# GNN node update: edge segment sums, three-layer MLP, layer norm, residual

A Trainium2 kernel in raw Bass, and a series of changes to it. Each change is traced through the code, then its result is given.

The sync queue streams edge features in quads of four 384-edge chunks into the eight-slot `ring`, with one `edges_loaded` semaphore per slot. The tensor engine sums each quad with one-hot matmuls into `part_ps`, the scalar engine copies the sums to `part`, and a second matmul with `place`, built by the pool engine, moves them to their node columns, where the vector engine adds them into `agg`. Interleaved with this, groups of 384 nodes are normalised, passed through three matmul layers, normalised again and added to the node features. A flag computed from the destination spans selects `fast` or `general` on each engine through `branch`. Every ordering between engines is an explicit semaphore wait.

## The inputs

The reference program's inputs, by name, type and shape:

~~~text
x: float32 [12500, 128]
src: int32 [200000]
dst: int32 [200000]
edge_attr_128: float32 [200000, 128]
L0_gnn_W1: float32 [256, 128]
L0_gnn_b1: float32 [128]
L0_gnn_W2: float32 [128, 128]
L0_gnn_b2: float32 [128]
L0_gnn_W3: float32 [128, 128]
L0_gnn_b3: float32 [128]
L0_gnn_ln_w: float32 [128]
L0_gnn_ln_b: float32 [128]
~~~

## The kernel

This version passes the check below. Parts that the changes do not touch are left out, as marked.

~~~python
from contextlib import ExitStack
import numpy as np
import concourse.bass as bass
from concourse import mybir
F32 = mybir.dt.float32
I32 = mybir.dt.int32
ALU = mybir.AluOpType
ACT = mybir.ActivationFunctionType
AX = mybir.AxisListType
P = 128
NODES, EDGES, D = 12500, 200000, 128
EPS = 1e-5
PER = 3
CHUNK = P * PER
WIN = 32
QC = P // WIN
HALF = QC // 2
LANDED = 2 * 16
QUAD = QC * CHUNK
QUADS = EDGES // QUAD
CHUNKS = QUADS * QC
TAIL0 = EDGES - CHUNK
DONE = CHUNKS * CHUNK - TAIL0
OCT = 2 * QC
GROUPS = NODES // CHUNK
LAST = GROUPS
LAST0 = GROUPS * CHUNK
LAST_PER = 2
LAST_N = NODES - LAST0
LAST_P = LAST_N // LAST_PER
LAST_CUT = LAST_P // 16 * 16
LAST_PARTS = ((0, LAST_CUT), (LAST_CUT, LAST_P))
ROWT = -(-(CHUNKS + 1) // P)
LROW = CHUNKS - (ROWT - 1) * P
NCOL = ROWT * P
RING = 8
SLACK = 96
NODES_PER_CHUNK = 24
BANK = 512
WINDOWS = -(-NODES // BANK)
AGG = WINDOWS * BANK
BLOCK = 12
BLOCKS = EDGES // (P * BLOCK)
REST = EDGES - BLOCKS * P * BLOCK
RP = 64
RC = REST // RP
TRIPLES = BLOCKS * BLOCK // 3 + 2
XAHEAD = 3
AHEAD = 6
SPARE = 20
OUT_PARTS = ((0, 48), (48, 96), (96, P))
STEPS = GROUPS - 1
ROUNDS = (STEPS - 3) // 2
STORED_EARLY = 8
WTS = 6 * 16
def gnn_kernel(nc, x, dst, edges, w1, b1, w2, b2, w3, b3, lnw, lnb, out):
    assert GROUPS == 32 and QUADS == 4 * STEPS + AHEAD and LAST_P * LAST_PER == LAST_N and RC * RP == REST
    with ExitStack() as ctx:
        def sb(name, shape, dt=F32):
            return ctx.enter_context(nc.sbuf_tensor(name, shape, dt))
        def sem(name):
            return ctx.enter_context(nc.semaphore(name))
        ring = sb("ring", [P, RING, QC * PER * D])
        agg = sb("agg", [P, AGG])
        xs = sb("xs", [P, GROUPS * CHUNK + LAST_PER * D])
        dst_i = sb("dst_i", [P, ROWT, CHUNK], I32)
        local = sb("local", [P, ROWT * CHUNK])
        local3 = local[:, :].rearrange("p (t k) -> p t k", t=ROWT)
        local_t = sb("local_t", [P, PER, NCOL])
        onehot = sb("onehot", [P, 2, OCT, PER, WIN])
        part = sb("part", [P, 2, D])
        place = sb("place", [P, 2, P])
        iota = sb("iota", [P, BANK])
        ident = sb("ident", [P, P])
        pidx = sb("pidx", [P, 1])
# ... lines 76 to 116 left out
        def bank(name):
            return ctx.enter_context(nc.psum_tensor(name, [P, BANK], F32))
# ... lines 119 to 137 left out
        span_ready = sem("span_ready")
        least_t_done = sem("least_t_done")
        least_row_ready = sem("least_row_ready")
        local_t_done = sem("local_t_done")
        local_t_ready = sem("local_t_ready")
        tail_masked = sem("tail_masked")
        base_ready = sem("base_ready")
        row_at_done = sem("row_at_done")
        row_at_ready = sem("row_at_ready")
        excess_ready = sem("excess_ready")
        excess_t_done = sem("excess_t_done")
        worst_ready = sem("worst_ready")
        flag_ready = sem("flag_ready")
        edges_loaded = [sem(f"edges_loaded{k}") for k in range(RING)]
        onehot_ready = sem("onehot_ready")
        seg_done = sem("seg_done")
        part_copied = sem("part_copied")
        rows_ready = sem("rows_ready")
        place_ready = sem("place_ready")
        placed = sem("placed")
        added = sem("added")
        dve_went_on = sem("dve_went_on")
        pool_went_on = sem("pool_went_on")
        dst2_loaded = sem("dst2_loaded")
        dst2_ready = sem("dst2_ready")
        block_loaded = [sem("block_loaded0"), sem("block_loaded1")]
        rest_loaded = sem("rest_loaded")
        block_done = sem("block_done")
        dense_ready = sem("dense_ready")
        dense_used = sem("dense_used")
        zeros_ready = sem("zeros_ready")
        window_done = sem("window_done")
        window_free = sem("window_free")
        x_stats_done = sem("x_stats_done")
        x_mv_ready = sem("x_mv_ready")
        x_std_ready = sem("x_std_ready")
        x_rstd_done = sem("x_rstd_done")
        x_shift_ready = sem("x_shift_ready")
        h_ready = sem("h_ready")
        h_transposed = sem("h_transposed")
        ht_ready = sem("ht_ready")
        x_biased = sem("x_biased")
        hid1_done = sem("hid1_done")
# ... lines 181 to 194 left out
        def half_of_edges(q, k):
            return edges[bass.ds(q * QUAD + k * (QUAD // 2), QUAD // 2), :].rearrange("(s p j) f -> p s (j f)", p=P, j=PER)
        def ring_slot(k):
            return ring[:, k, :].rearrange("p (s e) -> p s e", s=QC)
        def shape(g):
            return (LAST_P, LAST_PER) if isinstance(g, int) and g == LAST else (P, PER)
        def nth(g):
            return 1 if isinstance(g, int) and g == LAST else g + 2
        def group_rows(t, g):
            rows, per = shape(g)
            return t[bass.ds(g * CHUNK, rows * per), :].rearrange("(p j) f -> p (j f)", j=per)
        def last_rows(t, p0, p1):
            return t[LAST0 + p0 * LAST_PER:LAST0 + p1 * LAST_PER, :].rearrange("(p j) f -> p (j f)", j=LAST_PER)
        def xg(g, j=None):
            rows, per = shape(g)
            if j is None:
                return xs[0:rows, bass.ds(g * CHUNK, per * D)]
            return xs[0:rows, bass.ds(g * CHUNK + j * D, D)]
        def branch(eng, fast, general):
            eng.wait_ge(flag_ready, 1)
            fits = eng.value_load(flag_i[0:1, 0:1])
            with eng.If(fits != 0):
                fast()
            with eng.Else():
                general()
        with nc.Block() as block:
            @block.sync
            def _(sp):
# ... lines 223 to 228 left out
                sp.dma_start(dst_i[LROW:LROW + 1, ROWT - 1, :],
                             dst[TAIL0:EDGES].rearrange("(p k) -> p k", k=CHUNK)).then_inc(dst_loaded, 16)
                def load_x(g, par, before):
                    if not (isinstance(before, int) and before == 0):
                        sp.wait_ge(x_loaded[par], 16 * before)
                    sp.dma_start(xg(g), group_rows(x, g)).then_inc(x_loaded[par], 16)
                def load_quad(q, slot):
                    for k in range(2):
                        sp.dma_start(ring_slot(slot)[:, k * HALF:(k + 1) * HALF, :], half_of_edges(q, k)).then_inc(edges_loaded[slot], 16)
                load_quad(0, 0)
                for p0, p1 in LAST_PARTS:
# ... lines 240 to 246 left out
                def store(g):
                    sp.wait_ge(out_ready, g + 1)
                    sp.dma_start(group_rows(out, g), xg(g)).then_inc(stored, 16)
                def store_last(count):
                    sp.wait_ge(out_ready, count)
                    for p0, p1 in LAST_PARTS:
                        sp.dma_start(last_rows(out, p0, p1), xg(LAST)[p0:p1, :]).then_inc(stored, 16)
                def store_part(g, k):
                    p0, p1 = OUT_PARTS[k]
                    if k == 0:
                        sp.wait_ge(out_ready, g + 1)
                    rows = out[bass.ds(g * CHUNK + p0 * PER, (p1 - p0) * PER), :]
                    sp.dma_start(rows.rearrange("(p j) f -> p (j f)", j=PER),
                                 xs[p0:p1, bass.ds(g * CHUNK, CHUNK)]).then_inc(stored, 16)
                def store_two(g):
                    sp.wait_ge(out_ready, g + 2)
                    sp.dma_start(out[bass.ds(g * CHUNK, 2 * CHUNK), :].rearrange("(g p j) f -> p g (j f)", p=P, j=PER),
                                 xs[:, bass.ds(g * CHUNK, 2 * CHUNK)].rearrange("p (g e) -> p g e", g=2)).then_inc(stored, 16)
                def reload(q, slot):
                    sp.wait_ge(seg_done, q - RING + 1)
                    load_quad(q, slot)
                def fast():
                    for q in range(RING, RING + AHEAD):
                        reload(q, q % RING)
                    def step(i, par, pairs, g=None, parts=()):
                        load_x(i + XAHEAD, (par + XAHEAD) % 2, pairs + (par + XAHEAD) // 2)
                        for k in range(4):
                            reload(4 * i + RING + AHEAD + k, (4 * par + AHEAD + k) % RING)
                            if k in parts:
                                store_part(g, parts[k])
                    step(0, 0, 0)
                    with sp.Fori(0, ROUNDS - STORED_EARLY) as t:
                        step(2 * t + 1, 1, t)
                        step(2 * t + 2, 0, t + 1)
                    with sp.Fori(ROUNDS - STORED_EARLY, ROUNDS) as t:
                        g = t - (ROUNDS - STORED_EARLY)
                        step(2 * t + 1, 1, t, g, {0: 0, 3: 1})
                        step(2 * t + 2, 0, t + 1, g, {2: 2})
                    sp.wait_ge(seg_done, QUADS - RING + 1)
                    tail = QUADS % RING
                    sp.dma_start(ring[:, tail, 0:PER * D],
                                 edges[TAIL0:EDGES, :].rearrange("(p j) f -> p (j f)", j=PER)).then_inc(edges_loaded[tail], 16)
                    pairs = (GROUPS - 2 - STORED_EARLY) // 2
                    for k in range(pairs):
                        store_two(STORED_EARLY + 2 * k)
                    for g in range(STORED_EARLY + 2 * pairs, GROUPS - 1):
                        store(g)
                    store_last(GROUPS)
                    singles = GROUPS - STORED_EARLY - 2 * pairs
                    sp.wait_ge(stored, 16 * (len(OUT_PARTS) * STORED_EARLY + pairs + singles + len(LAST_PARTS)))
                def general():
                    d2 = dst_i[:, :, :].rearrange("p t k -> p (t k)")
                    sp.dma_start(d2[:, 0:BLOCKS * BLOCK].rearrange("p (b c) -> p b c", c=BLOCK),
                                 dst[0:BLOCKS * P * BLOCK].rearrange("(b p c) -> p b c", p=P, c=BLOCK)
                                 ).then_inc(dst2_loaded, 16)
                    sp.dma_start(d2[0:RP, BLOCKS * BLOCK:BLOCKS * BLOCK + RC],
                                 dst[EDGES - REST:EDGES].rearrange("(p c) -> p c", c=RC)).then_inc(dst2_loaded, 16)
                    for k in range(RING):
                        sp.wait_ge(edges_loaded[k], LANDED)
                    sp.dma_start(ring[0:RP, 4, 0:RC * D],
                                 edges[EDGES - REST:EDGES, :].rearrange("(p c) f -> p (c f)", c=RC)).then_inc(rest_loaded, 16)
                    with sp.Fori(0, WINDOWS) as w:
                        with sp.Fori(0, BLOCKS // 2) as b:
                            for par in range(2):
                                sp.wait_ge(block_done, w * BLOCKS + 2 * b + par + 1)
                                sp.dma_start(ring[:, par, :],
                                             edges[bass.ds((2 * b + par) * P * BLOCK, P * BLOCK), :]
                                             .rearrange("(p c) f -> p (c f)", c=BLOCK)).then_inc(block_loaded[par], 16)
                    load_x(XAHEAD, XAHEAD % 2, XAHEAD // 2)
                    with sp.Fori(2, GROUPS // 2) as t:
# ... lines 317 to 324 left out
            def _(pe):
                pe.wait_ge(ident_ready, 1)
                pe.wait_ge(vec_loaded, 3 * 16)
                nc.tensor.matmul(y_ps[:, 0:3 * D], signs[0:1, 0, :], vec_row[0:1, :, :].rearrange("o k f -> o (k f)"),
                                 start=True, stop=True).then_inc(vec_spread, 1)
                pe.wait_ge(least_ready, 1)
                for t in range(ROWT):
# ... lines 332 to 336 left out
                for t in range(ROWT):
                    if t >= len(banks):
                        pe.wait_ge(local_t_ready, t - len(banks) + 1)
                    for j in range(PER):
                        last = nc.tensor.transpose(banks[t % 3][:, j * P:(j + 1) * P], local3[:, t, j::PER], ident[:, :])
# ... lines 342 to 347 left out
                last.then_inc(row_at_done, 1)
                def seg(q, par_q, load_count, oct_ready=None):
                    slot = par_q % RING
                    pe.wait_ge(edges_loaded[slot], load_count)
                    if oct_ready is not None:
                        pe.wait_ge(onehot_ready, oct_ready)
# ... lines 354 to 360 left out
                    last.then_inc(seg_done, 1)
                def put(q, par_q, rows=P, free=True):
                    pe.wait_ge(part_copied, q + 1)
                    pe.wait_ge(place_ready, q + 1)
                    if free:
                        pe.wait_ge(added, q - 1)
                    nc.tensor.matmul(place_ps[par_q % 2][:, 0:P], part[0:rows, par_q % 2, :], place[0:rows, par_q % 2, :],
                                     start=True, stop=True).then_inc(placed, 1)
                def transpose_h(g):
                    rows, per = shape(g)
                    pe.wait_ge(h_ready, nth(g))
                    if rows == P:
                        pe.wait_ge(ht_ready, nth(g) - 1)
                    for j in range(per):
                        last = nc.tensor.transpose(ht_ps[:, j * rows:(j + 1) * rows], h[0:rows, j, :], ident[0:rows, 0:rows])
                    last.then_inc(h_transposed, 1)
                def layer1_x(g):
                    n = shape(g)[0] * shape(g)[1]
                    pe.wait_ge(ht_ready, nth(g))
                    t = h_t if n == CHUNK else h_last_t
                    nc.tensor.matmul(hid1_ps[:, 0:n], w1x[:, :], t[:, :], start=True, stop=False)
                def layer1_sums(g, sums=None):
                    n = shape(g)[0] * shape(g)[1]
                    if sums is not None:
                        pe.wait_ge(added, sums)
                    nc.tensor.matmul(hid1_ps[:, 0:n], w1a[:, :], agg[:, bass.ds(g * CHUNK, n)],
                                     start=False, stop=True).then_inc(hid1_done, 1)
                def layer1(g, sums=None):
                    layer1_x(g)
                    layer1_sums(g, sums)
                def layer2(g):
                    n = shape(g)[0] * shape(g)[1]
                    pe.wait_ge(hid1_ready, g + 1)
                    nc.tensor.matmul(hid2_ps[:, 0:n], w2s[:, :], hid1[:, 0:n], start=True, stop=True).then_inc(hid2_done, 1)
                def layer3(g):
                    pe.wait_ge(hid2_ready, g + 1)
                    pe.wait_ge(y_evacuated, g + 1)
                    for j in range(PER):
                        last = nc.tensor.matmul(y_ps[:, j * D:(j + 1) * D], hid2[:, j, :], w3s[:, :], start=True, stop=True)
                    last.then_inc(y_done, 1)
                def layer3_last_bias():
                    nc.tensor.matmul(y_last_ps[0:LAST_P, 0:LAST_PER * D].rearrange("p (j f) -> p j f", j=LAST_PER),
                                     signs[0:1, 0, 0:LAST_P],
                                     b3s[0:1, :].unsqueeze(1).to_broadcast([1, LAST_PER, D]), start=True, stop=False)
                def layer3_last():
                    pe.wait_ge(hid2_ready, LAST + 1)
                    for j in range(LAST_PER):
                        last = nc.tensor.matmul(y_last_ps[0:LAST_P, j * D:(j + 1) * D], hid2[:, j, 0:LAST_P], w3s[:, :],
                                                start=False, stop=j == LAST_PER - 1)
                    last.then_inc(y_done, 1)
                for q in range(2):
                    seg(q, q, LANDED, 1)
                transpose_h(LAST)
                pe.wait_ge(excess_ready, 1)
                nc.tensor.matmul(place_ps[1][0:1, 0:P], excess1[:, 0:1], ident[:, :], start=True, stop=True).then_inc(excess_t_done, 1)
                pe.wait_ge(local_t_ready, ROWT)
                for _ in range(SPARE):
                    nc.tensor.matmul(hid2_ps[0:WIN, 0:WIN], ident[:, 0:WIN], ident[:, 0:WIN], start=True, stop=True)
                def fast():
                    pe.wait_ge(wts_loaded, WTS)
                    for q in range(AHEAD):
                        if q >= 2:
                            pe.wait_ge(part_copied, q - 1)
                            seg(q, q, LANDED, q // 2 + 1)
                        if q >= 1:
                            put(q - 1, q - 1, free=q >= 3)
                    transpose_h(0)
                    def step(i, par, pairs):
                        for k in range(4):
                            turn_q = 4 * par + AHEAD + k
                            q = 4 * i + AHEAD + k
                            seg(q, turn_q, LANDED * (pairs + turn_q // RING + 1),
                                2 * i + AHEAD // 2 + k // 2 + 1 if k % 2 == 0 else None)
                            put(q - 1, turn_q - 1)
                            if k == 0:
                                layer1(i, 4 * i + AHEAD - 1)
                            elif k == 1:
                                layer2(i)
                            elif k == 2:
                                layer3(i)
                            else:
                                transpose_h(i + 1)
# ... lines 443 to 446 left out
                    def loads_of(quad):
                        return LANDED * (quad // RING + 1)
# ... lines 449 to 464 left out
                    slot = QUADS % RING
                    pe.wait_ge(onehot_ready, QUADS // 2 + 1)
                    pe.wait_ge(edges_loaded[slot], loads_of(QUADS) - LANDED + 16)
                    for j in range(PER):
                        last = nc.tensor.matmul(part_ps[QUADS % 2][0:WIN, 0:D], onehot[:, (QUADS // 2) % 2, 0, j, :],
# ... lines 470 to 479 left out
                def general():
# ... lines 481 to 483 left out
                    acc = part_ps[0]
                    def triple(lhs, n, par, count, stop=False):
                        pe.wait_ge(dense_ready, count)
                        for c in range(n):
# ... lines 488 to 492 left out
                    with pe.Fori(0, WINDOWS) as w:
                        pe.wait_ge(window_free, w + 1)
                        nc.tensor.matmul(acc[:, :], place[:, 0, :], iota[:, :], start=True, stop=False)
                        with pe.Fori(0, BLOCKS // 2) as b:
                            for par in range(2):
                                pe.wait_ge(block_loaded[par], w * (8 * BLOCKS) + b * 16 + 16)
                                for k in range(BLOCK // 3):
                                    triple(lambda c: ring[:, par, (3 * k + c) * D:(3 * k + c + 1) * D], 3, k % 2,
                                           w * TRIPLES + b * (2 * BLOCK // 3) + par * (BLOCK // 3) + k + 1)
                                nc.tensor.matmul(place_ps[0][0:1, 0:1], ident[:, 0:1], ident[:, 0:1],
                                                 start=True, stop=True).then_inc(block_done, 1)
                        triple(lambda c: ring[0:RP, 4, c * D:(c + 1) * D], 3, 0, w * TRIPLES + TRIPLES - 1)
                        triple(lambda c: ring[0:RP, 4, (3 + c) * D:(4 + c) * D], RC - 3, 1, w * TRIPLES + TRIPLES, stop=True)
                        nc.tensor.matmul(place_ps[0][0:1, 0:1], ident[:, 0:1], ident[:, 0:1],
                                         start=True, stop=True).then_inc(window_done, 1)
                    pe.wait_ge(window_free, WINDOWS + 1)
                    with pe.Fori(0, GROUPS) as g:
# ... lines 510 to 519 left out
            def _(act):
# ... lines 521 to 534 left out
                for t in range(ROWT):
                    act.wait_ge(local_t_done, t + 1)
                    nc.scalar.activation(local_t[:, :, t * P:(t + 1) * P],
                                         banks[t % 3][:, 0:CHUNK].rearrange("p (j s) -> p j s", j=PER), ACT.Copy
                                         ).then_inc(local_t_ready, 1)
                def copy_part(q, par_q, rows=P):
                    act.wait_ge(seg_done, q + 1)
                    nc.scalar.activation(part[0:rows, par_q % 2, :], part_ps[par_q % 2][0:rows, 0:D], ACT.Copy
                                         ).then_inc(part_copied, 1)
                def x_sqrt(g):
                    rows, per = shape(g)
                    act.wait_ge(x_mv_ready, nth(g))
                    nc.scalar.activation(x_std[0:rows, 0:per], x_mv[0:rows, 0:per, 1], ACT.Sqrt, bias=eps[0:rows, 0:1]
                                         ).then_inc(x_std_ready, 1)
                def normalise(g):
                    rows, per = shape(g)
                    act.wait_ge(x_shift_ready, nth(g))
                    for j in range(per):
                        last = nc.scalar.activation(h[0:rows, j, :], xg(g, j), ACT.Relu, bias=x_shift[0:rows, j:j + 1],
                                                    scale=x_rstd[0:rows, j:j + 1])
                    last.then_inc(h_ready, 1)
                def copy_ht(g):
                    rows, per = shape(g)
                    act.wait_ge(h_transposed, nth(g))
                    t = h_t if rows == P else h_last_t
                    nc.scalar.activation(t[:, :].rearrange("f (p j) -> f j p", j=per),
                                         ht_ps[:, 0:rows * per].rearrange("f (j p) -> f j p", j=per), ACT.Copy
                                         ).then_inc(ht_ready, 1)
                def relu1(g):
                    n = shape(g)[0] * shape(g)[1]
                    act.wait_ge(hid1_done, g + 1)
                    nc.scalar.activation(hid1[:, 0:n], hid1_ps[:, 0:n], ACT.Relu, bias=b1s[:, 0:1]).then_inc(hid1_ready, 1)
                def relu2(g):
                    rows, per = shape(g)
                    act.wait_ge(hid2_done, g + 1)
                    nc.scalar.activation(hid2[:, 0:per, 0:rows], hid2_ps[:, 0:rows * per].rearrange("f (p j) -> f j p", j=per), ACT.Relu,
                                         bias=b2s[:, 0:1]).then_inc(hid2_ready, 1)
                def y_sqrt(g):
                    rows, per = shape(g)
                    act.wait_ge(y_mv_ready, g + 1)
                    nc.scalar.activation(y_std[0:rows, 0:per], y_mv[0:rows, 0:per, 1], ACT.Sqrt, bias=eps[0:rows, 0:1]
                                         ).then_inc(y_std_ready, 1)
# ... lines 577 to 579 left out
                def fast():
                    act.wait_ge(wts_loaded, WTS)
                    for q in range(2):
                        copy_part(q, q)
                    x_sqrt(0)
                    normalise(0)
                    for q in range(2, AHEAD):
                        copy_part(q, q)
                    copy_ht(0)
                    def step(i, first=False, more_x=False):
                        q = 4 * i + AHEAD
                        copy_part(q, AHEAD)
                        relu1(i)
                        x_sqrt(i + 1)
                        copy_part(q + 1, AHEAD + 1)
                        relu2(i)
                        normalise(i + 1)
                        copy_part(q + 2, AHEAD + 2)
                        if not first:
                            y_sqrt(i - 1)
                        copy_part(q + 3, AHEAD + 3)
                        copy_ht(i + 1)
                        if more_x:
                            x_sqrt(i + 2)
                            normalise(i + 2)
                    step(0, first=True)
                    with act.Fori(1, STEPS - 2) as i:
                        step(i)
                    step(STEPS - 2, more_x=True)
                    q, g = QUADS - 4, GROUPS - 2
                    copy_part(q, q)
                    relu1(g)
                    copy_ht(g + 1)
                    copy_part(q + 1, q + 1)
                    relu2(g)
                    y_sqrt(g - 1)
                    copy_part(q + 2, q + 2)
                    copy_part(q + 3, q + 3)
                    relu1(g + 1)
                    y_sqrt(g)
                    copy_part(QUADS, QUADS, rows=WIN)
                    relu2(g + 1)
                    relu1(LAST)
                    relu2(LAST)
                    y_sqrt(g + 1)
                    act.wait_ge(y_centered, g + 2)
                    act.wait_ge(y_rstd_done, g + 2)
                    for j in range(PER):
                        nc.scalar.activation(z[:, j, :], z[:, j, :], ACT.Copy, scale=y_rstd[:, j:j + 1]).then_inc(z_scaled, 1)
                    y_sqrt(LAST)
                    act.wait_ge(full_out_ready, PER)
                    act.dma_start(group_rows(out, g + 1), xg(g + 1)).then_inc(stored, 16)
                def general():
                    act.wait_ge(wts_loaded, WTS)
                    with act.Fori(0, GROUPS) as g:
                        x_sqrt(g)
                        normalise(g)
                        copy_ht(g)
                        relu1(g)
                        relu2(g)
                        y_sqrt(g)
                    relu1(LAST)
                    relu2(LAST)
                    y_sqrt(LAST)
                branch(act, fast, general)
            @block.gpsimd
            def _(pool):
# ... lines 647 to 652 left out
                nc.gpsimd.memset(agg[:, :], 0.0).then_inc(agg_zeroed, 1)
                def rows_of(q, n, made):
                    if made:
                        pool.wait_ge(place_ready, q)
                    nc.gpsimd.tensor_copy(rows_at[:, 0:n], row_at[:, bass.ds(q, n)]).then_inc(rows_ready, 1)
                def placement(q, par_q, k, count, free=True):
                    if k == 0:
                        pool.wait_ge(rows_ready, count)
                    if free:
                        pool.wait_ge(placed, q - 1)
                        pool.sem_inc(pool_went_on, 1)
                    nc.gpsimd.tensor_scalar(place[:, par_q % 2, :], iota[:, 0:P], rows_at[:, k:k + 1], None,
                                            ALU.is_equal).then_inc(place_ready, 1)
                def bias_x(g):
                    rows, per = shape(g)
                    pool.wait_ge(h_ready, nth(g))
                    v = xg(g).rearrange("p (j f) -> p j f", j=per)
                    nc.gpsimd.tensor_tensor(v, v, lnbs[0:rows, :].unsqueeze(1).to_broadcast([rows, per, D]), ALU.add
                                            ).then_inc(x_biased, 1)
                pool.wait_ge(vecs_ready, 1)
                bias_x(LAST)
                def fast():
                    rows_of(0, AHEAD, False)
                    for q in range(2):
                        placement(q, q, q, 1, free=False)
                    bias_x(0)
                    for q in range(2, AHEAD):
                        placement(q, q, q, 1)
                    def step(i):
                        rows_of(4 * i + AHEAD, 4, True)
                        for k in range(4):
                            placement(4 * i + AHEAD + k, k, k, i + 2)
                        bias_x(i + 1)
                    with pool.Fori(0, STEPS) as i:
                        step(i)
                    rows_of(QUADS, 1, True)
                    placement(QUADS, QUADS, 0, STEPS + 2)
                    g = GROUPS - 1
                    pool.wait_ge(x_biased, nth(g))
                    for j in range(PER):
                        pool.wait_ge(z_scaled, j + 1)
                        nc.gpsimd.tensor_tensor(xg(g, j), z[:, j, :], xg(g, j), ALU.add).then_inc(full_out_ready, 1)
                def general():
                    with pool.Fori(0, GROUPS) as g:
                        bias_x(g)
                branch(pool, fast, general)
            @block.vector
            def _(dve):
                def stats_x(g, loaded, count):
                    rows, per = shape(g)
                    dve.wait_ge(loaded, count)
                    for j in range(per):
                        last = nc.vector.bn_stats(x_stats[0:rows, j, :], xg(g, j))
                    last.then_inc(x_stats_done, 1)
                def mean_x(g):
                    rows, per = shape(g)
                    dve.wait_ge(x_stats_done, nth(g))
                    dve.sem_inc(dve_went_on, 1)
                    for j in range(per):
                        last = nc.vector.bn_aggr(x_mv[0:rows, j, :], x_stats[0:rows, j, :])
                    last.then_inc(x_mv_ready, 1)
                def scale_x(g):
                    rows, per = shape(g)
                    dve.wait_ge(x_std_ready, nth(g))
                    nc.vector.reciprocal(x_rstd[0:rows, 0:per], x_std[0:rows, 0:per]).then_inc(x_rstd_done, 1)
                def shift_x(g):
                    rows, per = shape(g)
                    dve.wait_ge(x_rstd_done, nth(g))
                    nc.vector.scalar_tensor_tensor(x_shift[0:rows, 0:per], x_mv[0:rows, 0:per, 0], -1.0, x_rstd[0:rows, 0:per],
                                                   ALU.mult, ALU.mult).then_inc(x_shift_ready, 1)
                def make_onehot(m, par, free=True):
                    if free:
                        dve.wait_ge(seg_done, 2 * m - 2)
                    nc.vector.tensor_tensor(
# ... lines 727 to 729 left out
                        ALU.is_equal).then_inc(onehot_ready, 1)
                nc.vector.memset(dst_i[:, ROWT - 1, :], 0).then_inc(dst_padded, 1)
                nc.vector.memset(base_i[:, :], 0)
                nc.vector.memset(eps[:, :], EPS).then_inc(eps_ready, 1)
# ... lines 734 to 737 left out
                dve.wait_ge(iotas_ready, 1)
                nc.vector.tensor_scalar(ident[:, :], iota[:, 0:P], pidx[:, 0:1], None, ALU.is_equal).then_inc(ident_ready, 1)
                for s in range(QC):
                    rows = slice(s * WIN, (s + 1) * WIN)
# ... lines 742 to 749 left out
                nc.vector.tensor_reduce(span[:, :], local3, AX.X, ALU.max)
                nc.vector.tensor_tensor(turn[:, :], turn[:, :], least[:, :], ALU.subtract).then_inc(span_ready, 1)
                dve.wait_ge(local_t_ready, 1)
                make_onehot(0, 0, free=False)
                make_onehot(1, 1, free=False)
                dve.wait_ge(least_row_ready, 1)
                nc.vector.tensor_copy(base_i[0:1, 3:3 + QUADS + 1], least_row[0:1, 0:4 * QUADS + 1:QC]).then_inc(base_ready, 1)
                stats_x(LAST, last_x_loaded, 16 * len(LAST_PARTS))
                mean_x(LAST)
                dve.wait_ge(row_at_done, 1)
                nc.vector.tensor_scalar(row_at[:, :], place_ps[0][:, 0:QUADS + 1], widx[:, 0:1], None, ALU.add).then_inc(row_at_ready, 1)
                dve.wait_ge(span_ready, 1)
                dve.wait_ge(row_at_ready, 1)
# ... lines 763 to 765 left out
                nc.vector.tensor_reduce(excess[:, 3:4], turn[:, 0:ROWT - 1], AX.X, ALU.max)
                nc.vector.tensor_copy(excess[0:LROW + 1, 4:5], turn[0:LROW + 1, ROWT - 1:ROWT]).then_inc(span_ready, 1)
                dve.wait_ge(span_ready, 2)
                nc.vector.tensor_scalar(excess[:, 0:1], excess[:, 0:1], float(WIN - 1), None, ALU.subtract)
                nc.vector.tensor_scalar(excess[:, 1:2], excess[:, 1:2], float(P - 1), None, ALU.subtract)
                nc.vector.tensor_scalar(excess[:, 2:3], excess[:, 2:3], -1.0, None, ALU.mult).then_inc(span_ready, 1)
                dve.wait_ge(span_ready, 3)
                nc.vector.tensor_reduce(excess1[:, 0:1], excess[:, :], AX.X, ALU.max).then_inc(excess_ready, 1)
                scale_x(LAST)
                shift_x(LAST)
                dve.wait_ge(local_t_ready, ROWT)
                whole = DONE // PER
                nc.vector.memset(local_t[0:whole, DONE % PER:PER, CHUNKS:CHUNKS + 1], -1.0)
                nc.vector.memset(local_t[0:whole + 1, 0:DONE % PER, CHUNKS:CHUNKS + 1], -1.0).then_inc(tail_masked, 1)
                dve.wait_ge(excess_t_done, 1)
                nc.vector.tensor_reduce(worst[:, :], place_ps[1][0:1, 0:P], AX.X, ALU.max).then_inc(worst_ready, 1)
                dve.wait_ge(worst_ready, 1)
                nc.vector.tensor_scalar(flag_i[:, :], worst[:, :], 0.0, None, ALU.is_le).then_inc(flag_ready, 1)
                def bases(q0, n):
                    _, values = nc.values_load_multi_w_load_instructions(
                        base_i[0:1, bass.ds(q0 + 3, n)], engines=[mybir.EngineType.DVE], min_val=0, max_val=AGG - P,
                        skip_runtime_bounds_check_because="the least of dst, which names a node")
                    return values
                def add(q, par_q, base):
                    dve.wait_ge(placed, q + 1)
                    if not (isinstance(q, int) and q == 0):
                        dve.wait_ge(added, q)
                    v = agg[:, bass.ds(base, P)]
                    nc.vector.tensor_tensor(v, place_ps[par_q % 2][:, 0:P], v, ALU.add).then_inc(added, 1)
                def take_y(g):
                    dve.wait_ge(y_done, g + 1)
                    nc.vector.tensor_tensor(y[:, :, :], y_ps[:, 0:CHUNK].rearrange("p (j f) -> p j f", j=PER),
                                            b3s[:, :].unsqueeze(1).to_broadcast([P, PER, D]), ALU.add).then_inc(y_evacuated, 1)
                def z_of(g, j):
                    rows, per = shape(g)
                    return z[:, j, :] if rows == P else y[0:rows, j, :]
                def y_of(g, j):
                    rows, per = shape(g)
                    return y[:, j, :] if rows == P else y_last_ps[0:rows, j * D:(j + 1) * D]
# ... lines 805 to 813 left out
                def mean_y(g):
                    rows, per = shape(g)
                    dve.wait_ge(y_stats_done, g + 1)
                    dve.sem_inc(dve_went_on, 1)
                    for j in range(per):
                        last = nc.vector.bn_aggr(y_mv[0:rows, j, :], y_stats[0:rows, j, :])
                    last.then_inc(y_mv_ready, 1)
                def center_y(g):
                    rows, per = shape(g)
                    dve.wait_ge(y_mv_ready, g + 1)
                    for j in range(per):
                        last = nc.vector.scalar_tensor_tensor(z_of(g, j), y_of(g, j), y_mv[0:rows, j, 0:1], lnws[0:rows, :],
                                                              ALU.subtract, ALU.mult)
                    last.then_inc(y_centered, 1)
                def scale_y(g):
                    rows, per = shape(g)
                    dve.wait_ge(y_std_ready, g + 1)
                    r = y_rstd if rows == P else y_last_rstd
                    nc.vector.reciprocal(r[0:rows, 0:per], y_std[0:rows, 0:per]).then_inc(y_rstd_done, 1)
# ... lines 833 to 850 left out
                def fast():
# ... lines 852 to 866 left out
                    add(4, 4, base[4])
                    def step(i, par, pairs, first=False, more_x=False):
                        make_onehot(2 * i + 4, 0)
                        base = bases(4 * i + AHEAD - 1, 4)
                        q = 4 * i + AHEAD - 1
                        add(q, 1, base[0])
                        stats_x(i + 1, x_loaded[1 - par], 16 * (pairs + par) + 16)
                        if not first:
                            take_y(i - 1)
                        add(q + 1, 0, base[1])
                        mean_x(i + 1)
                        if not first:
                            stats_y(i - 1)
                        scale_x(i + 1)
                        shift_x(i + 1)
                        if not first:
                            mean_y(i - 1)
                        add(q + 2, 1, base[2])
                        if not first:
                            center_y(i - 1)
                        make_onehot(2 * i + 5, 1)
                        if more_x:
                            stats_x(i + 2, x_loaded[par], 16 * pairs + 32)
                            mean_x(i + 2)
                        add(q + 3, 0, base[3])
                        if more_x:
                            scale_x(i + 2)
                            shift_x(i + 2)
                        if not first:
                            scale_y(i - 1)
                            output(i - 1)
# ... lines 898 to 930 left out
                def general():
# ... lines 932 to 937 left out
                    for k in range(RING):
                        dve.wait_ge(edges_loaded[k], LANDED)
                    nc.vector.memset(place[:, 0, :], 0.0).then_inc(zeros_ready, 1)
                    nc.vector.memset(local[RP:P, BLOCKS * BLOCK:BLOCKS * BLOCK + RC], -1.0)
# ... lines 942 to 946 left out
                    dve.sem_inc(window_free, 1)
                    def dense(col, n, par, count, rows=P):
                        dve.wait_ge(dense_used, count)
                        for c in range(n):
                            last = nc.vector.tensor_scalar(ring[0:rows, 2 + par, c * BANK:(c + 1) * BANK], iota[0:rows, :],
                                                           local[0:rows, bass.ds(col + c, 1)], None, ALU.is_equal)
                        last.then_inc(dense_ready, 1)
                    with dve.Fori(0, WINDOWS) as w:
# ... lines 955 to 961 left out
                        dve.wait_ge(dense_ready, w * TRIPLES + TRIPLES)
                        nc.vector.tensor_scalar(local[:, 0:cols], local[:, 0:cols], float(BANK), None, ALU.subtract).then_inc(dst2_ready, 1)
                        dve.wait_ge(window_done, w + 1)
                        nc.vector.tensor_copy(agg[:, bass.ds(w * BANK, BANK)], part_ps[0][:, :]).then_inc(window_free, 1)
                    def group(g, par, pairs):
                        stats_x(g, x_loaded[par], 16 * pairs + 16)
                        mean_x(g)
                        scale_x(g)
                        shift_x(g)
                        finish(g)
# ... lines 972 to 976 left out
_INS = ["x", "dst", "edge_attr_128", "L0_gnn_W1", "L0_gnn_b1", "L0_gnn_W2", "L0_gnn_b2", "L0_gnn_W3", "L0_gnn_b3",
        "L0_gnn_ln_w", "L0_gnn_ln_b"]
def kernel(**inputs):
# ... lines 980 to 983 left out
    for name in _INS:
        a = np.ascontiguousarray(inputs[name])
        arrays[f"in_{name}"] = a
        args.append(nc.dram_tensor(f"in_{name}", a.shape, mybir.dt.from_np(a.dtype), kind="ExternalInput").ap())
    args.append(nc.dram_tensor("out_x", (NODES, D), F32, kind="ExternalOutput").ap())
# ... lines 989 to 992 left out
~~~

## The check

Each version is built for the chip and then run in the instruction-level simulator with its race detector on. The run must end, and the outputs must be finite and agree with the reference within bounds. A version can fail by a data race (a PSUM bank conflict among them), a semaphore race, a deadlock, NaN or inf, wrong values, a read of memory that it has not written, or a refusal by the build. The simulator fills memory that was never written with NaN and refuses most reads of bytes that still belong to an earlier tile.

## Change 1, to the kernel above

~~~diff
--- before.py
+++ after.py
@@ -47,10 +47,12 @@
 TRIPLES = BLOCKS * BLOCK // 3 + 2
 XAHEAD = 3
 AHEAD = 6
+UNDERWAY = 3
 SPARE = 20
 OUT_PARTS = ((0, 48), (48, 96), (96, P))
 STEPS = GROUPS - 1
 ROUNDS = (STEPS - 3) // 2
+LEVEL_FROM = 2
 STORED_EARLY = 8
 WTS = 6 * 16
 def gnn_kernel(nc, x, dst, edges, w1, b1, w2, b2, w3, b3, lnw, lnb, out):
@@ -156,6 +158,7 @@
         place_ready = sem("place_ready")
         placed = sem("placed")
         added = sem("added")
+        sp_went_on = sem("sp_went_on")
         dve_went_on = sem("dve_went_on")
         pool_went_on = sem("pool_went_on")
         dst2_loaded = sem("dst2_loaded")
@@ -268,16 +271,25 @@
                 def fast():
                     for q in range(RING, RING + AHEAD):
                         reload(q, q % RING)
-                    def step(i, par, pairs, g=None, parts=()):
+                    def few_underway(turn, pairs):
+                        n = turn - UNDERWAY
+                        sp.wait_ge(edges_loaded[n % RING], LANDED * (pairs + n // RING + 1))
+                        sp.sem_inc(sp_went_on, 1)
+                    def step(i, par, pairs, g=None, parts=(), level=False):
                         load_x(i + XAHEAD, (par + XAHEAD) % 2, pairs + (par + XAHEAD) // 2)
                         for k in range(4):
+                            if level:
+                                few_underway(4 * par + RING + AHEAD + k, pairs)
                             reload(4 * i + RING + AHEAD + k, (4 * par + AHEAD + k) % RING)
                             if k in parts:
                                 store_part(g, parts[k])
                     step(0, 0, 0)
-                    with sp.Fori(0, ROUNDS - STORED_EARLY) as t:
+                    with sp.Fori(0, LEVEL_FROM) as t:
                         step(2 * t + 1, 1, t)
                         step(2 * t + 2, 0, t + 1)
+                    with sp.Fori(LEVEL_FROM, ROUNDS - STORED_EARLY) as t:
+                        step(2 * t + 1, 1, t, level=True)
+                        step(2 * t + 2, 0, t + 1, level=True)
                     with sp.Fori(ROUNDS - STORED_EARLY, ROUNDS) as t:
                         g = t - (ROUNDS - STORED_EARLY)
                         step(2 * t + 1, 1, t, g, {0: 0, 3: 1})
@@ -413,9 +425,8 @@
                 transpose_h(LAST)
                 pe.wait_ge(excess_ready, 1)
                 nc.tensor.matmul(place_ps[1][0:1, 0:P], excess1[:, 0:1], ident[:, :], start=True, stop=True).then_inc(excess_t_done, 1)
-                pe.wait_ge(local_t_ready, ROWT)
                 for _ in range(SPARE):
-                    nc.tensor.matmul(hid2_ps[0:WIN, 0:WIN], ident[:, 0:WIN], ident[:, 0:WIN], start=True, stop=True)
+                    nc.tensor.matmul(place_ps[1][0:WIN, P:P + WIN], ident[:, 0:WIN], ident[:, 0:WIN], start=True, stop=True)
                 def fast():
                     pe.wait_ge(wts_loaded, WTS)
                     for q in range(AHEAD):
~~~

The change makes the sync queue wait, in part of its loop, for an earlier quad to land before each reload, moves the spare matmuls from `hid2_ps` to `place_ps[1]`, and drops the `local_t_ready` wait before them. Two things are to be checked: whether every `edges_loaded` count in `few_underway` is reached by loads already issued, and whether the spare matmuls stay clear of the vector engine's read of `place_ps[1]` into `worst`.

With `t` from 2 to 5, `step(2 * t + 1, 1, t, level=True)` reloads quads 8t+18 to 8t+21, with `n` from 15 to 18. At t = 2, k = 0 it awaits `edges_loaded[7]` at 32·(2+1+1) = 128: quad 31, the fourth load of slot 7 (7, 15, 23, 31), issued three reloads before. The even steps give `n` from 11 to 14, again the quad three back. Each count belongs to a load already issued, so the sync queue moves on.

The matmul on `excess1` writes `place_ps[1][0:1, 0:P]` and posts `excess_t_done`. The twenty matmuls into `place_ps[1][0:WIN, P:P + WIN]` follow it in the tensor queue with no wait between. On that same post the vector engine reads `place_ps[1][0:1, 0:P]` into `worst`.

Both use one 2 KiB bank and the quadrant of partitions 0 to 31. The Trainium skill's PSUM page counts two engines in one bank and quadrant at once as a collision, disjoint columns included. No wait orders the read against these later writes, so they race.

Verdict: it fails with a data race.

Result: the version failed with a data race.

~~~text
PsumBankConflict: PSUM bank conflict (core 0): DVE READ(place_ps1) and the earlier PE WRITE(place_ps1) both use PSUM bank 3, partitions 0-31, and nothing orders them: the earlier instruction is PE instruction #67 and engine DVE is only synchronized with PE instructions through #56. Two engines may not access one 2048-byte PSUM bank within the same 32-partition quadrant at the same time, reads included and whether or not their bytes overlap (here partitions 0-31 on PE and 0-0 on DVE): the bank is one single-ported RAM per partition and the hardware does not arbitrate. On trn2 the NEFF runs to completion and NRT reports TRAINIUM_NC_ERROR_TYPE_PSUM_COLLISION (NRT_EXEC_COMPLETED_WITH_ERR, code 1004), a colliding read can return corrupted data and a colliding Activation or DVE write is mostly dropped; measured for every pairing of a PE write, an Activation read or write and a DVE read or write in one block, clean across quadrants and across banks. Order the two with a semaphore wait, or put them on different banks. (neuron-cc's scheduler fences such pairs, in a pass concourse does not run; Tile serializes the accesses to each PSUM bank.)
[cut]
~~~

## Change 2, to the kernel above

~~~diff
--- before.py
+++ after.py
@@ -612,12 +612,10 @@
                     copy_ht(g + 1)
                     copy_part(q + 1, q + 1)
                     relu2(g)
-                    y_sqrt(g - 1)
                     copy_part(q + 2, q + 2)
                     copy_part(q + 3, q + 3)
                     relu1(g + 1)
                     y_sqrt(g)
-                    copy_part(QUADS, QUADS, rows=WIN)
                     relu2(g + 1)
                     relu1(LAST)
                     relu2(LAST)
@@ -685,8 +683,6 @@
                         bias_x(i + 1)
                     with pool.Fori(0, STEPS) as i:
                         step(i)
-                    rows_of(QUADS, 1, True)
-                    placement(QUADS, QUADS, 0, STEPS + 2)
                     g = GROUPS - 1
                     pool.wait_ge(x_biased, nth(g))
                     for j in range(PER):
~~~

The change removes `y_sqrt(g - 1)` and `copy_part(QUADS, QUADS, rows=WIN)` from the scalar engine's closing sequence, and `rows_of` and `placement` for `QUADS` from the pool engine's. Two things are to be checked: whether every remaining wait on `part_copied` and `place_ready` is reached with the tail's data in `part` and `place`, and whether `y_std_ready` reaches each count `scale_y` awaits with that group's `y_std` written.

`copy_part` is left with 2 + 4 + 30·4 + 4 = 130 calls, and `placement` with 6 + 31·4 = 130. `put` awaits `q + 1` of both, so quads 0 to 129 are served. The tail, summed in `part_ps[QUADS % 2]`, is quad 130 and needs 131 of each, one more than the calls left. In the scalar queue `y_sqrt(g - 1)` stood ahead of that copy, so its loss is met first.

The steps post `y_std_ready` 29 times, for groups 0 to 28. `scale_y(29)` awaits 30, and the thirtieth post is now `y_sqrt(g)`, behind `relu1(g + 1)`. That needs `hid1_done` 32 from `layer1_sums`, which follows a wait on the vector engine's own `added`.

Even with every add made, the scalar queue has only 31 posts ahead of `act.wait_ge(y_rstd_done, g + 2)`, count 32. `scale_y(31)` owes the thirty-second `y_rstd_done` but awaits `y_std_ready` 32, and the next post, `y_sqrt(LAST)`, is behind the scalar wait. `z_scaled` stays 0 while the pool engine awaits 1: a deadlock.

Verdict: it deadlocks.

Result: the version deadlocked.

~~~text
DeadlockException: Deadlock detected!
simulate(): machine quiescent with 19 timeline(s) still parked — deadlock:
  core 0 I-1231: parked on DeviceAcquire { device: Engine { engine: PE, component: WAIT_STAGE }, role: OTHER, parts: DeviceParts { mask: 65535, mode: 0 } }
  core 0 I-1231: parked on SemWait { wait: SyncWait { sync_type: semaphore, id: 143, ant_name: Some("added"), wait_mode: sem_ge_imm, wait_value: Some(129), wait_reg: None }, receive_overhead_ns: 29 }
  core 0 I-1234: parked on DeviceAcquire { device: Engine { engine: PE, component: WAIT_STAGE }, role: OTHER, parts: DeviceParts { mask: 65535, mode: 0 } }
  core 0 I-1593: parked on SemWait { wait: SyncWait { sync_type: semaphore, id: 166, ant_name: Some("hid1_done"), wait_mode: sem_ge_imm, wait_value: Some(32), wait_reg: None }, receive_overhead_ns: 8 }
[cut]
~~~

## Change 3, to the kernel above

~~~diff
--- before.py
+++ after.py
@@ -47,10 +47,12 @@
 TRIPLES = BLOCKS * BLOCK // 3 + 2
 XAHEAD = 3
 AHEAD = 6
+UNDERWAY = 3
 SPARE = 20
 OUT_PARTS = ((0, 48), (48, 96), (96, P))
 STEPS = GROUPS - 1
 ROUNDS = (STEPS - 3) // 2
+LEVEL_FROM = 2
 STORED_EARLY = 8
 WTS = 6 * 16
 def gnn_kernel(nc, x, dst, edges, w1, b1, w2, b2, w3, b3, lnw, lnb, out):
@@ -156,6 +158,7 @@
         place_ready = sem("place_ready")
         placed = sem("placed")
         added = sem("added")
+        sp_went_on = sem("sp_went_on")
         dve_went_on = sem("dve_went_on")
         pool_went_on = sem("pool_went_on")
         dst2_loaded = sem("dst2_loaded")
@@ -268,16 +271,25 @@
                 def fast():
                     for q in range(RING, RING + AHEAD):
                         reload(q, q % RING)
-                    def step(i, par, pairs, g=None, parts=()):
+                    def few_underway(turn, pairs):
+                        n = turn - UNDERWAY
+                        sp.wait_ge(edges_loaded[n % RING], LANDED * (pairs + n // RING + 1))
+                        sp.sem_inc(sp_went_on, 1)
+                    def step(i, par, pairs, g=None, parts=(), level=False):
                         load_x(i + XAHEAD, (par + XAHEAD) % 2, pairs + (par + XAHEAD) // 2)
                         for k in range(4):
+                            if level:
+                                few_underway(4 * par + RING + AHEAD + k, pairs)
                             reload(4 * i + RING + AHEAD + k, (4 * par + AHEAD + k) % RING)
                             if k in parts:
                                 store_part(g, parts[k])
                     step(0, 0, 0)
-                    with sp.Fori(0, ROUNDS - STORED_EARLY) as t:
+                    with sp.Fori(0, LEVEL_FROM) as t:
                         step(2 * t + 1, 1, t)
                         step(2 * t + 2, 0, t + 1)
+                    with sp.Fori(LEVEL_FROM, ROUNDS - STORED_EARLY) as t:
+                        step(2 * t + 1, 1, t, level=True)
+                        step(2 * t + 2, 0, t + 1, level=True)
                     with sp.Fori(ROUNDS - STORED_EARLY, ROUNDS) as t:
                         g = t - (ROUNDS - STORED_EARLY)
                         step(2 * t + 1, 1, t, g, {0: 0, 3: 1})
@@ -612,12 +624,10 @@
                     copy_ht(g + 1)
                     copy_part(q + 1, q + 1)
                     relu2(g)
-                    y_sqrt(g - 1)
                     copy_part(q + 2, q + 2)
                     copy_part(q + 3, q + 3)
                     relu1(g + 1)
                     y_sqrt(g)
-                    copy_part(QUADS, QUADS, rows=WIN)
                     relu2(g + 1)
                     relu1(LAST)
                     relu2(LAST)
@@ -685,8 +695,6 @@
                         bias_x(i + 1)
                     with pool.Fori(0, STEPS) as i:
                         step(i)
-                    rows_of(QUADS, 1, True)
-                    placement(QUADS, QUADS, 0, STEPS + 2)
                     g = GROUPS - 1
                     pool.wait_ge(x_biased, nth(g))
                     for j in range(PER):
~~~

The change adds `few_underway` waits before some reloads in the sync queue, and removes `y_sqrt(g - 1)` and the `QUADS` calls of `copy_part`, `rows_of` and `placement`. Two things are to be checked: whether each `edges_loaded` count in `few_underway` belongs to a load already issued, and whether `part_copied`, `place_ready` and `y_std_ready` still reach every count that the tensor and vector engines await.

At t = 2, k = 1, `step(2 * t + 1, 1, t, level=True)` reloads quad 35 with `n` = 16: `edges_loaded[0]` at 32·(2+2+1) = 160. Quad 32 is the fifth load of slot 0 (0, 8, 16, 24, 32), issued three reloads before. The even step gives `n` 11 to 14, slots 3 to 6, also three quads back. These loads land without further work by the sync queue.

Calls left: 130 of `copy_part`, 130 of `placement`, enough for `put` on quads 0 to 129; the tail, quad 130, needs 131 of each. `y_std_ready` falls short earlier in the scalar queue. The steps post 29. `scale_y(29)` awaits 30, now posted by `y_sqrt(g)`, behind `relu1(g + 1)`, hence behind `hid1_done` 32 and the tensor engine's wait on `added`.

Whatever adds are made, `act.wait_ge(y_rstd_done, g + 2)` asks for 32 after 31 posts. The thirty-second comes from `scale_y(31)`, which awaits `y_std_ready` 32; `y_sqrt(LAST)`, the next post, is behind that scalar wait. `z_scaled` therefore never reaches the 1 that `pool.wait_ge(z_scaled, j + 1)` first awaits.

Verdict: it deadlocks.

Result: the version deadlocked.

~~~text
DeadlockException: Deadlock detected!
simulate(): machine quiescent with 19 timeline(s) still parked — deadlock:
  core 0 I-1454: parked on DeviceAcquire { device: Engine { engine: PE, component: WAIT_STAGE }, role: OTHER, parts: DeviceParts { mask: 65535, mode: 0 } }
  core 0 I-1454: parked on SemWait { wait: SyncWait { sync_type: semaphore, id: 143, ant_name: Some("added"), wait_mode: sem_ge_imm, wait_value: Some(129), wait_reg: None }, receive_overhead_ns: 29 }
  core 0 I-1457: parked on DeviceAcquire { device: Engine { engine: PE, component: WAIT_STAGE }, role: OTHER, parts: DeviceParts { mask: 65535, mode: 0 } }
  core 0 I-1816: parked on SemWait { wait: SyncWait { sync_type: semaphore, id: 167, ant_name: Some("hid1_done"), wait_mode: sem_ge_imm, wait_value: Some(32), wait_reg: None }, receive_overhead_ns: 8 }
[cut]
~~~

## Change 4, to the kernel above

This one passes the check and is taken as given; later changes start from it.

~~~diff
--- before.py
+++ after.py
@@ -47,7 +47,6 @@
 TRIPLES = BLOCKS * BLOCK // 3 + 2
 XAHEAD = 3
 AHEAD = 6
-SPARE = 20
 OUT_PARTS = ((0, 48), (48, 96), (96, P))
 STEPS = GROUPS - 1
 ROUNDS = (STEPS - 3) // 2
@@ -413,9 +412,6 @@
                 transpose_h(LAST)
                 pe.wait_ge(excess_ready, 1)
                 nc.tensor.matmul(place_ps[1][0:1, 0:P], excess1[:, 0:1], ident[:, :], start=True, stop=True).then_inc(excess_t_done, 1)
-                pe.wait_ge(local_t_ready, ROWT)
-                for _ in range(SPARE):
-                    nc.tensor.matmul(hid2_ps[0:WIN, 0:WIN], ident[:, 0:WIN], ident[:, 0:WIN], start=True, stop=True)
                 def fast():
                     pe.wait_ge(wts_loaded, WTS)
                     for q in range(AHEAD):
~~~

## Change 5, on top of change 4

~~~diff
--- before.py
+++ after.py
@@ -47,9 +47,11 @@
 TRIPLES = BLOCKS * BLOCK // 3 + 2
 XAHEAD = 3
 AHEAD = 6
+UNDERWAY = 3
 OUT_PARTS = ((0, 48), (48, 96), (96, P))
 STEPS = GROUPS - 1
 ROUNDS = (STEPS - 3) // 2
+LEVEL_FROM = 2
 STORED_EARLY = 8
 WTS = 6 * 16
 def gnn_kernel(nc, x, dst, edges, w1, b1, w2, b2, w3, b3, lnw, lnb, out):
@@ -155,6 +157,7 @@
         place_ready = sem("place_ready")
         placed = sem("placed")
         added = sem("added")
+        sp_went_on = sem("sp_went_on")
         dve_went_on = sem("dve_went_on")
         pool_went_on = sem("pool_went_on")
         dst2_loaded = sem("dst2_loaded")
@@ -267,16 +270,25 @@
                 def fast():
                     for q in range(RING, RING + AHEAD):
                         reload(q, q % RING)
-                    def step(i, par, pairs, g=None, parts=()):
+                    def few_underway(turn, pairs):
+                        n = turn - UNDERWAY
+                        sp.wait_ge(edges_loaded[n % RING], LANDED * (pairs + n // RING + 1))
+                        sp.sem_inc(sp_went_on, 1)
+                    def step(i, par, pairs, g=None, parts=(), level=False):
                         load_x(i + XAHEAD, (par + XAHEAD) % 2, pairs + (par + XAHEAD) // 2)
                         for k in range(4):
+                            if level:
+                                few_underway(4 * par + RING + AHEAD + k, pairs)
                             reload(4 * i + RING + AHEAD + k, (4 * par + AHEAD + k) % RING)
                             if k in parts:
                                 store_part(g, parts[k])
                     step(0, 0, 0)
-                    with sp.Fori(0, ROUNDS - STORED_EARLY) as t:
+                    with sp.Fori(0, LEVEL_FROM) as t:
                         step(2 * t + 1, 1, t)
                         step(2 * t + 2, 0, t + 1)
+                    with sp.Fori(LEVEL_FROM, ROUNDS - STORED_EARLY) as t:
+                        step(2 * t + 1, 1, t, level=True)
+                        step(2 * t + 2, 0, t + 1, level=True)
                     with sp.Fori(ROUNDS - STORED_EARLY, ROUNDS) as t:
                         g = t - (ROUNDS - STORED_EARLY)
                         step(2 * t + 1, 1, t, g, {0: 0, 3: 1})
@@ -413,6 +425,8 @@
                 pe.wait_ge(excess_ready, 1)
                 nc.tensor.matmul(place_ps[1][0:1, 0:P], excess1[:, 0:1], ident[:, :], start=True, stop=True).then_inc(excess_t_done, 1)
                 def fast():
+                    for _ in range(20):
+                        nc.tensor.matmul(place_ps[1][0:WIN, P:P + WIN], ident[:, 0:WIN], ident[:, 0:WIN], start=True, stop=True)
                     pe.wait_ge(wts_loaded, WTS)
                     for q in range(AHEAD):
                         if q >= 2:
~~~

The change adds `few_underway` waits before some reloads in the sync queue, and puts twenty matmuls into columns of `place_ps[1]` at the start of the tensor engine's `fast`. Two things are to be checked: whether each `edges_loaded` count in `few_underway` is reached by loads already issued, and whether the vector engine's read of `place_ps[1]` into `worst` has ended before those matmuls write that bank.

The level steps run for `t` from 2 to 5. At t = 5, k = 3 the odd step reloads quad 61 with `n` = 18: `edges_loaded[2]` at 32·(5+2+1) = 256. Quad 58, three back, is the eighth load of slot 2 (2, 10, ..., 58), and eight loads of two DMAs post 8·32 = 256. In the even step `n` is 11 to 14 and the count 32·(6+1+1) = 256: quads 59 to 62, the eighth loads of slots 3 to 6. All are issued earlier in this queue and land by themselves, so every wait ends.

The vector engine reads `place_ps[1][0:1, 0:P]` into `worst`, posts `worst_ready`, waits for it, writes `flag_i` and posts `flag_ready`. `branch` waits for `flag_ready` before it enters `fast`, so the read has ended when the twenty matmuls start.

The next vector read of that bank is `add(1, ...)`, which awaits `placed` 2 from `put(1, 1)`. The Trainium skill's TensorE page has matmuls complete in program order, so the twenty are over by then; their columns 128 to 159 also miss `0:P`.

Verdict: it passes the check.

Result: the version passed the check.

## Change 6, on top of change 4

~~~diff
--- before.py
+++ after.py
@@ -608,12 +608,10 @@
                     copy_ht(g + 1)
                     copy_part(q + 1, q + 1)
                     relu2(g)
-                    y_sqrt(g - 1)
                     copy_part(q + 2, q + 2)
                     copy_part(q + 3, q + 3)
                     relu1(g + 1)
                     y_sqrt(g)
-                    copy_part(QUADS, QUADS, rows=WIN)
                     relu2(g + 1)
                     relu1(LAST)
                     relu2(LAST)
@@ -681,8 +679,6 @@
                         bias_x(i + 1)
                     with pool.Fori(0, STEPS) as i:
                         step(i)
-                    rows_of(QUADS, 1, True)
-                    placement(QUADS, QUADS, 0, STEPS + 2)
                     g = GROUPS - 1
                     pool.wait_ge(x_biased, nth(g))
                     for j in range(PER):
~~~

The change takes `y_sqrt(g - 1)` and `copy_part(QUADS, QUADS, rows=WIN)` out of the scalar engine's ending, and the pool engine's `rows_of` and `placement` for `QUADS` out of its own. Two things are to be checked: whether `y_std_ready` reaches every count that `scale_y` awaits with the matching `y_std` in place, and whether `part_copied` and `place_ready` reach the counts the tensor engine awaits for the tail chunk.

The scalar steps 1 to 29 call `y_sqrt` for groups 0 to 28: 29 posts of `y_std_ready`. After them `g` is 30, and the ending goes to `y_sqrt(g)`. `scale_y(29)` awaits 30, so its post would come from group 30's call, which stands behind `relu1(g + 1)`. That call needs `hid1_done` 32, posted by `layer1_sums` behind a wait on `added`, which the vector engine itself must raise.

With all adds granted, the count still fails. The scalar queue has only 29 + 2 = 31 posts ahead of `act.wait_ge(y_rstd_done, g + 2)`, 32. `scale_y(31)` would make `y_rstd_done` 32 but awaits `y_std_ready` 32; the next post, `y_sqrt(LAST)`, is queued behind the scalar wait. The multiplications that raise `z_scaled` lie behind it too, and the pool engine awaits `z_scaled` 1. The circle is closed.

`part_copied` and `place_ready` end at 130 each, while `put` for quad 130 needs 131: a second fault. The removed copy stood after `relu1(g + 1)` in the scalar queue, past the missing `y_sqrt(g - 1)`, so the first is met first.

Verdict: it deadlocks.

Result: the version deadlocked.

~~~text
DeadlockException: Deadlock detected!
simulate(): machine quiescent with 19 timeline(s) still parked — deadlock:
  core 0 I-1210: parked on DeviceAcquire { device: Engine { engine: PE, component: WAIT_STAGE }, role: OTHER, parts: DeviceParts { mask: 65535, mode: 0 } }
  core 0 I-1210: parked on SemWait { wait: SyncWait { sync_type: semaphore, id: 143, ant_name: Some("added"), wait_mode: sem_ge_imm, wait_value: Some(129), wait_reg: None }, receive_overhead_ns: 29 }
  core 0 I-1213: parked on DeviceAcquire { device: Engine { engine: PE, component: WAIT_STAGE }, role: OTHER, parts: DeviceParts { mask: 65535, mode: 0 } }
  core 0 I-1572: parked on SemWait { wait: SyncWait { sync_type: semaphore, id: 166, ant_name: Some("hid1_done"), wait_mode: sem_ge_imm, wait_value: Some(32), wait_reg: None }, receive_overhead_ns: 8 }
[cut]
~~~
